# A change to a kernel

A Trainium2 kernel in raw Bass. Each change is traced through the code before it is run; then its result is given, and at the end why.

## The inputs

From the reference program:

~~~python
kernel_name = 'mk_xattn_seq_d1_seqx_r8_4beb77'
~~~

The reference program's inputs, by name, type and shape:

~~~text
x: float32 [16, 64, 128]
ctx_1024: float32 [16, 64, 128]
L0_xattn_sa_wq: float32 [128, 128]
L0_xattn_sa_bq: float32 [128]
L0_xattn_sa_wk: float32 [128, 128]
L0_xattn_sa_bk: float32 [128]
L0_xattn_sa_wv: float32 [128, 128]
L0_xattn_sa_bv: float32 [128]
L0_xattn_sa_wo: float32 [128, 128]
L0_xattn_sa_bo: float32 [128]
L0_xattn_ca_wq: float32 [128, 128]
L0_xattn_ca_bq: float32 [128]
L0_xattn_ca_wk: float32 [128, 128]
L0_xattn_ca_bk: float32 [128]
L0_xattn_ca_wv: float32 [128, 128]
L0_xattn_ca_bv: float32 [128]
L0_xattn_ca_wo: float32 [128, 128]
L0_xattn_ca_bo: float32 [128]
L0_xattn_ln1_g: float32 [128]
L0_xattn_ln1_b: float32 [128]
L0_xattn_ln2_g: float32 [128]
L0_xattn_ln2_b: float32 [128]
L0_xattn_ln3_g: float32 [128]
L0_xattn_ln3_b: float32 [128]
L0_xattn_router_w: float32 [128, 8]
L0_xattn_router_b: float32 [8]
L0_xattn_e_w1: float32 [8, 128, 512]
L0_xattn_e_b1: float32 [8, 512]
L0_xattn_e_w2: float32 [8, 512, 128]
L0_xattn_e_b2: float32 [8, 128]
~~~

## The kernel

This version passes the check below. Parts that the changes do not touch are left out, as marked.

~~~python
from contextlib import ExitStack
import concourse.bass as bass
from concourse import mybir
F32 = mybir.dt.float32
F32R = mybir.dt.float32r
BF16 = mybir.dt.bfloat16
ALU = mybir.AluOpType
ACT = mybir.ActivationFunctionType
AX = mybir.AxisListType
P = 128
D = 128
SEQ = 64
HEADS = 16
HD = D // HEADS
EPS = 1e-5
MASKED = -1e30
def build_decoder_layer(nc, x, ctx, sa, ca, ln, router_w, router_b, w1, b1, w2, b2, out):
    NSEQ = x.shape[0]
    TILES = NSEQ * SEQ // P
    UNITS = 2 * TILES
    E, _, FF = w1.shape
    FC = FF // P
    CH = 512
    CHUNKS = TILES * P // CH
    TPC = CH // P
    STEPS = CHUNKS * E
    SCALE = float(HD) ** -0.5
# ... lines 28 to 34 stand in the diff
    w1_v = w1.rearrange("e d f -> d e f")
    w2_v = w2.rearrange("e (k p) d -> p e k d", p=P)
    att = [sa, ca]
    with ExitStack() as stack:
        def sb(name, shape, dt=F32):
            return stack.enter_context(nc.sbuf_tensor(name, shape, dt))
        def ps(name, shape):
            return stack.enter_context(nc.psum_tensor(name, shape, F32))
        def sem(name):
            return stack.enter_context(nc.semaphore(name))
        scores_ps = ps("scores_ps", [P, 2, 2, 512])
        probsT_ps = ps("probsT_ps", [P, 2, 512])
        act_ps = ps("act_ps", [P, 512])
        dve_ps = ps("dve_ps", [P, 512])
        LOGITS = 256
# ... lines 50 to 54 left out
        NB1 = E * FC
        bias_rows = sb("bias_rows", [NB1 + E, D])
        bias_cols = sb("bias_cols", [P, NB1 + E])
        col = {n: sb(f"col_{n}", [D, 1]) for n in ["bq0", "bk0", "bq1", "bk1", "g0", "b0", "g1", "b1"]}
        bc = {n: sb(f"bc_{n}", [P, D]) for n in ["bv0", "bv1", "bo0", "bo1", "g0", "b0", "g2", "b2"]}
        rb_bc = sb("rb_bc", [P, E])
        rw_sb = sb("rw_sb", [D, E])
        select = sb("select", [2 * E, E, P], F32R)
        ident = sb("ident", [P, P])
# ... lines 64 to 67 left out
        rank = sb("rank", [P, E])
        w1_raw = sb("w1_raw", [D, 2, FF])
        w1_hi = sb("w1_hi", [D, E, FF], F32R)
        w1_lo = sb("w1_lo", [D, E, FF], F32R)
        y2T_hi = sb("y2T_hi", [P, TILES * P], F32R)
        y2T_lo = sb("y2T_lo", [P, TILES * P], F32R)
# ... lines 74 to 91 left out
        r_one = sb("r_one", [P, 8, TILES])
        gate = sb("gate", [P, TILES, E])
        gate_parts = sb("gate_parts", [P, TILES, 2, E], F32R)
# ... lines 95 to 102 left out
        h_hi, h_lo = (sb(n, [P, 2 * FC, CH], F32R) for n in ("h_hi", "h_lo"))
        gate_rows = sb("gate_rows", [2 * E, TILES * P], F32R)
        h_raw = probs[:].rearrange("p s (n t) -> p (s n) t", t=CH)
        acc = probsT[:, 0]
        term = probsT[:, 1].rearrange("p (n t) -> p n t", n=2)
        gate_all = yT[:, 0].rearrange("p (n t) -> p n t", n=2)[:, :, 0:CH]
        r_buf = vals[:, 0].rearrange("p t h v -> p (t h v)")[:, 0:9 * TILES * E].rearrange(
# ... lines 110 to 116 left out
        src_in = [[sem(f"src_in{a}{i}") for i in range(2)] for a in range(2)]
        w_in = {k: sem(f"w_in_{k[1]}{k[0]}") for k in wqkvo}
        col_in = {k: sem(f"col_in_{k}") for k in col if k[0:2] in ("bq", "bk")}
        bv_in = [sem(f"bv_in{a}") for a in range(2)]
        lnp_in, bo0_in, bias_in, small_in, bias_done = (
            sem("lnp_in"), sem("bo0_in"), sem("bias_in"), sem("small_in"), sem("bias_done"))
        biasT_ready = sem("biasT_ready")
        keys_in = [sem(f"keys_in{s}") for s in range(4)]
        w1_in = [sem(f"w1_in{e}") for e in range(E)]
        w2_in = [sem(f"w2_in{e}") for e in range(E)]
        zeroed, vals_zeroed = sem("zeroed"), [sem(f"vals_zeroed{a}") for a in range(2)]
        consts = sem("consts")
        pro_ready, pro_act, pro_dve = sem("pro_ready"), sem("pro_act"), sem("pro_dve")
        spread_act, spread_dve = sem("spread_act"), sem("spread_dve")
        q_ready, q_used = sem("q_ready"), sem("q_used")
        scores_ready, max_ready, shifted = sem("scores_ready"), sem("max_ready"), sem("shifted")
        probs_ready, probsT_ready, probsT_copied = sem("probs_ready"), sem("probsT_ready"), sem("probsT_copied")
        pv_ready, weighed_ready, weighedT_ready = sem("pv_ready"), sem("weighed_ready"), sem("weighedT_ready")
        rsum_ready, mixed_ready = sem("rsum_ready"), sem("mixed_ready")
        mixedT_ready, mixedT_used = sem("mixedT_ready"), sem("mixedT_used")
        proj_ready, summed_ready, stats_ready = sem("proj_ready"), sem("summed_ready"), sem("stats_ready")
        mv_ready, veps_ready, rstd_ready = sem("mv_ready"), sem("veps_ready"), sem("rstd_ready")
        xn_ready, xnT_ready, yT_ready = sem("xn_ready"), sem("xnT_ready"), sem("yT_ready")
# ... lines 140 to 147 stand in the diff
        gate_cast, select_ready, normed_ready, term_ready, accT_ready, accT_used = sem("gate_cast"), sem("select_ready"), sem("normed_ready"), sem("term_ready"), sem("accT_ready"), sem("accT_used")
        up_ready, gelu_ready, down_ready, acc_ready = sem("up_ready"), sem("gelu_ready"), sem("down_ready"), sem("acc_ready")
        l3chain, ve3_ready, rstd3_ready, y_ready, stored = (
            sem("l3chain"), sem("ve3_ready"), sem("rstd3_ready"), [sem(f"y_ready{p}") for p in range(CHUNKS + 1)], sem("stored"))
        chain_g = sem("chain_g")
# ... lines 153 to 156 left out
        OPENING = [n for n, o in enumerate(side) if o[4] is None]
        def side_bank(n):
            if side[n][4] is not None:
                return scores_ps[:, (side[n][4] + 1) % 2, 0, :]
            return scores_ps[:, n // 2, n % 2, :] if n < 4 else probsT_ps[:, n - 4, :]
# ... lines 162 to 164 left out
        def product(what, a, part):
            return next(n for n, o in enumerate(side) if o[:3] == (what, a, part))
        def side_of(rnd):
            return next((n for n, o in enumerate(side) if o[4] == rnd), None)
        B1_ROUND = TILES + 4
        ACT_HEADS = 6
        PARTS = [(c * TPC, TPC) for c in range(CHUNKS - 1)] + [(TILES - TPC, TPC // 2), (TILES - TPC // 2, TPC // 2)]
# ... lines 172 to 177 stand in the diff
            half = TILES // 2
            def column(n, v):
                return sp.dma_start(col[n][:], v.rearrange("(d a) -> d a", a=1))
            def load_w(a, n):
                sp.dma_start(wqkvo[a, n][:], att[a]["w" + n]).then_inc(w_in[a, n], 16)
            def load_src(a, i):
                dst, src = ((x_sb, x_tok), (ctx_sb, ctx_tok))[a]
                sp.dma_start(dst[:, i * half:(i + 1) * half, :], src[:, i * half:(i + 1) * half, :]).then_inc(src_in[a][i], 16)
# ... lines 186 to 199 left out
            def spread_keys(s):
# ... lines 201 to 204 left out
                if s >= 2:
                    sp.wait_ge(scores_ready, (s - 1) * TPC)
                for h in range(HEADS):
                    r = slice(h * HD, (h + 1) * HD)
# ... lines 209 to 247 left out
        def _(act):
# ... lines 249 to 260 left out
            def q_copy(u):
# ... lines 262 to 266 left out
                nc.scalar.activation(qT[:, u % 2, :], act_ps[:, 0:P], ACT.Identity,
                                     bias=col[f"bq{a}"][:]).then_inc(q_used, 1)
# ... lines 269 to 277 left out
            def mixedT_copy(t):
                u = t - 3
                if 0 <= u < UNITS:
                    act.wait_ge(mixedT_ready, u + 1)
                    if u >= 2:
                        act.wait_ge(proj_ready, u - 1)
                    nc.scalar.copy(mixedT[:, u % 2, :], act_ps[:, 0:P]).then_inc(mixedT_used, 1)
            def yT_copy(t):
                u = t - 4
                if u >= 0:
                    n, tile = u // TILES, u % TILES
                    act.wait_ge(xnT_ready, u + 1)
                    if u == 0:
                        act.wait_ge(lnp_in, 16 * 7)
                    nc.scalar.activation(yT[:, n, tile * P:(tile + 1) * P], act_ps[:, 0:P], ACT.Identity,
                                         bias=col[f"b{n}"][:], scale=col[f"g{n}"][:]).then_inc(yT_ready, 1)
            def weighed_copy(t):
                u = t - 2
                if 0 <= u < UNITS:
                    act.wait_ge(pv_ready, u + 1)
                    if u >= 2:
                        act.wait_ge(weighedT_ready, u - 1)
                    elif u == 0:
                        act.wait_ge(select_ready, 1)
                    nc.scalar.copy(weighed[:, u % 2, :], scores_ps[:, (t + 1) % 2, 1, :]).then_inc(weighed_ready, 1)
            def queries(t):
                if t + 1 < UNITS:
                    q_copy(t + 1)
                if t == B1_ROUND:
                    act.wait_ge(biasT_ready, 1)
                    nc.scalar.copy(bias_cols[:], act_ps[:, 128:128 + NB1 + E]).then_inc(bias_done, 1)
            def probsT_copy(t):
                u = t - 1
                if 0 <= u < UNITS:
                    if u >= 2:
                        act.wait_ge(pv_ready, u - 1)
                    for half in range(2):
                        act.wait_ge(probsT_ready, 2 * u + half + 1)
                        nc.scalar.copy(probsT[:, u % 2, half * 512:half * 512 + 512],
                                       probsT_ps[:, half, :]).then_inc(probsT_copied, 1)
# ... lines 318 to 320 left out
            def exponentials(t):
                if t < UNITS:
                    act.wait_ge(shifted, t + 1)
                    nc.scalar.activation(probs[:, t % 2, :], probs[:, t % 2, :], ACT.Exp,
                                         scale=SCALE).then_inc(probs_ready, 1)
            def w1_leading(t):
                e = t - 2
                if 0 <= e < E:
                    act.wait_ge(w1_in[e], 16)
                    nc.scalar.copy(w1_hi[:, e, :], w1_raw[:, e % 2, :]).then_inc(w1_hi_ready, 1)
                e = t - 3 * TPC
                if 0 <= e < E:
# ... lines 333 to 339 stand in the diff
                queries(t)
                probsT_copy(t)
# ... lines 342 to 379 stand in the diff
            src_sb = [x_sb, ctx_sb]
            def side_product(n):
                what, a, part, who, rnd = side[n]
                bank = side_bank(n)
                if what == "T":
                    pe.wait_ge(src_in[a][part], 16)
                    for j in range(4):
                        mm = nc.tensor.transpose(bank[:, j * P:(j + 1) * P], src_sb[a][:, part * 4 + j, :], ident[:])
                elif what == "K":
# ... lines 389 to 391 left out
                    mm = nc.tensor.matmul(bank, wqkvo[a, "k"][:], srcT[:, a, part * 512:part * 512 + 512],
                                          start=True, stop=True)
                else:
# ... lines 395 to 397 left out
                    for j in range(4):
                        b = part * 4 + j
                        for r in range(2):
                            mm = nc.tensor.matmul(bank[r * SEQ:(r + 1) * SEQ, j * D:(j + 1) * D],
                                                  srcT[:, a, b * SEQ:(b + 1) * SEQ], wqkvo[a, "v"][:],
                                                  start=True, stop=True)
                mm.then_inc(pro_ready, 1)
            def q_product(u):
# ... lines 406 to 412 left out
                else:
                    pe.wait_ge(yT_ready, tile + 1)
                    rhs = yT[:, 0, tile * P:(tile + 1) * P]
                nc.tensor.matmul(act_ps[:, 0:P], wqkvo[a, "q"][:], rhs, start=True, stop=True).then_inc(q_ready, 1)
# ... lines 417 to 423 left out
            def scores(t, half):
                if t >= UNITS:
                    return
                slot = t % 2
# ... lines 428 to 447 left out
                for b in range(2):
                    mm = nc.tensor.matmul(
# ... lines 450 to 454 left out
            def mixed_transpose(t):
                u, w = t - 4, t - 3
                if 0 <= w < UNITS:
                    pe.wait_ge(mixed_ready, w + 1)
                    if u - 1 >= 0:
                        pe.wait_ge(yT_ready, u)
                    nc.tensor.transpose(act_ps[:, 0:P], mixed[:, w % 2, :], ident[:]).then_inc(mixedT_ready, 1)
            def project(t):
                w = t - 3
                if 0 <= w < UNITS:
                    pe.wait_ge(mixedT_used, w + 1)
                    pe.wait_ge(w_in[w // TILES, "o"], 16)
                    nc.tensor.matmul(dve_ps[:, 0:D], mixedT[:, w % 2, :], wqkvo[w // TILES, "o"][:],
                                     start=True, stop=True).then_inc(proj_ready, 1)
            def xn_transpose(t):
                u = t - 4
                if u >= 0:
                    pe.wait_ge(xn_ready, u + 1)
                    nc.tensor.transpose(act_ps[:, 0:P], xn[:, u % 2, :], ident[:]).then_inc(xnT_ready, 1)
# ... lines 474 to 481 left out
            def weigh(t):
                v, other = t - 2, (t + 1) % 2
                if 0 <= v < UNITS:
                    a, tile = v // TILES, v % TILES
                    pe.wait_ge(probsT_copied, 2 * v + 2)
                    pe.wait_ge(pro_dve, read_count(product("V", a, tile // 2))[1])
                    pe.wait_ge(shifted, min(t, UNITS))
                    for hp in range(HP):
                        r = (hp % 2) * SEQ
                        mm = nc.tensor.matmul(
                            scores_ps[r:r + VW, other, 1, (hp // 2) * P:(hp // 2 + 1) * P],
                            vals[:, a, tile, hp, :], probsT[:, v % 2, hp * P:(hp + 1) * P], start=True, stop=True)
                    mm.then_inc(pv_ready, 1)
            def queries(t):
                u, w = t - 4, t - 3
                if t + 1 < UNITS:
                    if u >= 0:
                        pe.wait_ge(yT_ready, u + 1)
                    elif w >= 0:
                        pe.wait_ge(mixedT_used, w + 1)
                    if t == B1_ROUND:
                        pe.wait_ge(bias_in, 16 * 2)
                        nc.tensor.transpose(act_ps[:, 128:128 + NB1 + E], bias_rows[:],
                                            ident[0:NB1 + E, 0:NB1 + E]).then_inc(biasT_ready, 1)
                    q_product(t + 1)
            def probs_transpose(t):
                p = t - 1
                if 0 <= p < UNITS:
                    pe.wait_ge(probs_ready, p + 1)
                    for half in range(2):
                        if p >= 1:
                            pe.wait_ge(probsT_copied, 2 * p - 1 + half)
                        else:
                            pe.wait_ge(*read_count(OPENING[4 + half]))
                        for j in range(4):
                            hp = half * 4 + j
                            mm = nc.tensor.transpose(probsT_ps[:, half, j * P:(j + 1) * P],
                                                     probs[:, p % 2, hp * P:(hp + 1) * P], ident[:])
                        mm.then_inc(probsT_ready, 1)
            def logits(t):
                u = t - 4
                if u >= TILES:
                    tile = u % TILES
                    if u == TILES:
                        pe.wait_ge(small_in, 16 * 4)
                        pe.wait_ge(bias_done, 1)
                    pe.wait_ge(yT_ready, u + 1)
                    if t + 1 < UNITS:
# ... lines 530 to 536 stand in the diff
                if 0 <= v < UNITS:
                    pe.wait_ge(weighed_ready, v + 1)
                    if w >= 0:
                        pe.wait_ge(summed_ready, w + 1)
# ... lines 541 to 547 stand in the diff
                project(t)
                xn_transpose(t)
                side_stage(t)
# ... lines 551 to 572 stand in the diff
                if g >= 2:
                    pe.wait_ge(term_ready, g - 1)
                if g == E + 1:
                    pe.wait_ge(accT_used, 1)
                halves = 2 if g == STEPS - 1 else 1
                for half in range(halves):
                    t = slice(half * CH // 2, (half + 1) * CH // 2) if halves == 2 else slice(0, CH)
                    if half == 1:
                        pe.wait_ge(term_ready, g)
                    for k in range(FC):
                        n = g * FC + k
                        pe.wait_ge(h_lo_ready, n + 1)
                        for i, (w, h) in enumerate(((w2_hi, h_hi), (w2_lo, h_hi), (w2_hi, h_lo))):
# ... lines 586 to 596 stand in the diff
                i, n = PARTS[p]
                pe.wait_ge(acc_ready, {LATE: STEPS + 1, LATE - 1: STEPS}.get(p, (p + 1) * E))
                for j in range(n):
# ... lines 600 to 619 stand in the diff
            transpose_sum(2)
        @block.vector
        def _(dve):
            def side_read(n):
                what, a, part, who, _ = side[n]
# ... lines 625 to 632 left out
                for par in range(2):
                    r = slice(par * SEQ, (par + 1) * SEQ)
                    for b in range(2):
                        src = side_bank(n)[r, :].rearrange("p (t b h r d) -> p t b h r d", t=2, b=2, h=HP, r=2)[:, :, b, :, par, :]
                        bias = bc[f"bv{a}"][r, :].rearrange("p (h r d) -> p h r d", h=HP, r=2)[:, :, par, :]
                        bias = bias.unsqueeze(1).broadcast_to((SEQ, 2, HP, HD))
                        c = (b * 2 + par) * HD
                        ins = nc.vector.tensor_tensor(vals[r, a, part * 2:part * 2 + 2, :, c:c + HD], src, bias, ALU.add)
# ... lines 641 to 650 left out
            for h in range(ACT_HEADS, HEADS):
                nc.vector.tensor_scalar(keys_bd[:, 0, :, h, :], keysT[:, 0, 0:8, :], own_head[:, h:h + 1], None,
                                        ALU.mult).then_inc(spread_dve, 1)
            side_read(4)
            side_read(5)
            def residual(t):
                w = t - 3
                if 0 <= w < UNITS:
                    n, tile = w // TILES, w % TILES
                    dve.wait_ge(proj_ready, w + 1)
                    if w == 0:
                        dve.wait_ge(res0_ready, 1)
                    if n == 1:
                        dve.wait_ge(res_ready, tile + 1)
                    nc.vector.tensor_tensor(summed[:, w % 2, :], dve_ps[:, 0:D], res[:, n, tile, :],
                                            ALU.add).then_inc(summed_ready, 1)
                    dve.wait_ge(summed_ready, w + 1)
                    nc.vector.bn_stats(stats[:, w % 2, :], summed[:, w % 2, :]).then_inc(stats_ready, 1)
                    dve.wait_ge(stats_ready, w + 1)
                    nc.vector.bn_aggr(mv[:, w % 2, :], stats[:, w % 2, :]).then_inc(mv_ready, 1)
                    dve.wait_ge(mv_ready, w + 1)
                    nc.vector.tensor_scalar(veps[:, w % 2:w % 2 + 1], mv[:, w % 2, 1:2], EPS, None,
                                            ALU.add).then_inc(veps_ready, 1)
# ... lines 674 to 682 left out
            def shift(t):
                if t < UNITS:
# ... lines 685 to 687 left out
                    nc.vector.tensor_tensor(
                        probs[:, t % 2, :].rearrange("p (h k) -> p h k", k=SEQ),
                        scores_ps[:, t % 2].rearrange("p a (h k) -> p (a h) k", k=SEQ),
                        top[:, t % 2, :].unsqueeze(2).broadcast_to((P, HEADS, SEQ)), ALU.subtract).then_inc(shifted, 1)
            def normalise(t):
                w = t - 3
                if 0 <= w < UNITS:
                    dve.wait_ge(rstd_ready, w + 1)
                    if w >= 2:
                        dve.wait_ge(xnT_ready, w - 1)
                        dve.wait_ge(gx_ready, min(w - 1, TILES))
                    nc.vector.tensor_scalar(xn[:, w % 2, :], summed[:, w % 2, :], mv[:, w % 2, 0:1],
                                            rstd[:, w % 2:w % 2 + 1], ALU.subtract, ALU.mult).then_inc(xn_ready, 1)
            def mix(t):
                u = t - 2
                if 0 <= u < UNITS:
                    dve.wait_ge(weighedT_ready, u + 1)
                    wt = dve_ps[:].rearrange("p (h x) -> p h x", x=SEQ)
                    nc.vector.reciprocal(rsum[:, u % 2, :].rearrange("p (h r) -> p h r", r=2),
                                         wt[:, :, 4 * HD:4 * HD + 2]).then_inc(rsum_ready, 1)
                    dve.wait_ge(rsum_ready, u + 1)
                    if u >= 2:
                        dve.wait_ge(mixedT_ready, u - 1)
                    for b in range(2):
                        q = slice(b * SEQ, (b + 1) * SEQ)
                        ins = nc.vector.tensor_tensor(
                            mixed[q, u % 2, :].rearrange("p (h r d) -> p h r d", h=HP, r=2),
                            wt[q, :, b * 2 * HD:(b + 1) * 2 * HD].rearrange("p h (r d) -> p h r d", r=2),
# ... lines 716 to 722 stand in the diff
                shift(t)
                mix(t)
                if t == 1:
                    zero_vals(1)
                normalise(t)
            count = [0]
            def link(ins):
                count[0] += 1
# ... lines 731 to 780 stand in the diff
                halves = 2 if g == STEPS - 1 else 1
                if e > 0:
                    dve.wait_ge(acc_ready, g)
                for half in range(halves):
                    w = CH // halves
                    t = slice(half * w, (half + 1) * w)
                    tok = slice(c * CH + half * w, c * CH + (half + 1) * w)
                    dve.wait_ge(down_ready, g + half + 1)
                    nc.vector.scalar_tensor_tensor(term[:, g % 2, t], probsT_ps[:, (g + half) % 2, t],
                                                   bias_cols[:, NB1 + e:NB1 + e + 1], gate_all[:, g % 2, t],
                                                   ALU.add, ALU.mult).then_inc(term_ready, 1)
                    dve.wait_ge(term_ready, g + half + 1)
                    nc.vector.tensor_tensor(acc[:, tok], term[:, g % 2, t], (yT[:, 1] if e == 0 else acc)[:, tok],
                                            ALU.add).then_inc(acc_ready, 1)
# ... lines 795 to 798 left out
            def statistics(p):
# ... lines 800 to 812 left out
                nc.vector.tensor_scalar(ve3[:, i0:i0 + n], mv3[:, i0:i0 + n, 1], EPS, None, ALU.add).then_inc(ve3_ready, 1)
                return z
            def apply(p, z):
                i0, n = PARTS[p]
                s = slice(i0, i0 + n)
                dve.wait_ge(rstd3_ready, p + 1)
                for j in range(n):
                    nc.vector.tensor_scalar(normed[:, i0 + j, :], z[:, j, :], mv3[:, i0 + j, 0:1], rstd3[:, i0 + j:i0 + j + 1],
                                            ALU.subtract, ALU.mult).then_inc(normed_ready, 1)
                if p == LATE:
                    dve.wait_ge(normed_ready, i0 + n)
                    link3(nc.vector.tensor_tensor(normed[:, s], normed[:, s],
                                                  bc["g2"][:].unsqueeze(1).broadcast_to((P, n, D)), ALU.mult))
# ... lines 826 to 835 stand in the diff
                    apply(0, z0)
            add_expert(STEPS - 1)
            z1 = statistics(1)
            z2 = statistics(2)
            apply(1, z1)
            apply(2, z2)
        @block.gpsimd
        def _(pool):
            gc = [0]
            def link(ins):
                gc[0] += 1
                ins.then_inc(chain_g, 1)
                pool.wait_ge(chain_g, gc[0])
            link(nc.gpsimd.memset(own_head[:], 1.0))
            link(nc.gpsimd.affine_select(out=own_head[:], in_=own_head[:], compare_op=ALU.is_ge, fill=0.0, base=0,
# ... lines 851 to 854 left out
            link(nc.gpsimd.memset(ident[:], 0.0))
            nc.gpsimd.affine_select(out=ident[:], in_=ident[:], compare_op=ALU.not_equal, fill=1.0, base=0,
                                    pattern=[[-1, P]], channel_multiplier=1).then_inc(consts, 1)
            pool.wait_ge(consts, 2)
            nc.gpsimd.tensor_copy(ident_bf[:], ident[:]).then_inc(consts, 1)
            pool.wait_ge(consts, 3)
            link(nc.gpsimd.memset(mask_bf[:], 0.0))
# ... lines 862 to 870 left out
            pool.dma_start(bias_rows[0:NB1, :], b1.rearrange("e (k f) -> (e k) f", f=P)).then_inc(bias_in, 16)
# ... lines 872 to 963 left out
~~~

## The check

Each version is built for the chip and then run in the instruction-level simulator with its race detector on. The run must end, and the outputs must be finite and agree with the reference within bounds. A version can fail by a data race, a semaphore race, a deadlock, NaN or inf, wrong values, a read of memory that it has not written, or a refusal by the build. The simulator fills memory that was never written with NaN and refuses most reads of bytes that still belong to an earlier tile.

## Change 1, to the kernel above

~~~diff
--- before.py
+++ after.py
@@ -28,7 +28,6 @@
     HP = HEADS // 2
     SW = HEADS * SEQ
     SETW = 2 * TPC * SW
-    LAST = UNITS + 4
     x_tok = x.rearrange("(t b) s d -> (b s) t d", b=2)
     ctx_tok = ctx.rearrange("(t b) s d -> (b s) t d", b=2)
     out_tok = out.rearrange("(t b) s d -> (b s) t d", b=2)
@@ -140,8 +139,8 @@
         res0_ready, gx_ready, res_ready = sem("res0_ready"), sem("gx_ready"), sem("res_ready")
         w1_hi_ready, w1_lo_ready = sem("w1_hi_ready"), sem("w1_lo_ready")
         y2T_hi_ready, y2T_lo_ready = sem("y2T_hi_ready"), sem("y2T_lo_ready")
-        logits_ready, rchain, r_exp_in, r_exp = sem("logits_ready"), sem("rchain"), sem("r_exp_in"), sem("r_exp")
-        gate_ready, gate_parts_ready = sem("gate_ready"), sem("gate_parts_ready")
+        logits_ready, logits_used, rchain, r_exp_in, r_exp = sem("logits_ready"), sem("logits_used"), sem("rchain"), sem("r_exp_in"), sem("r_exp")
+        gate_parts_ready = sem("gate_parts_ready")
         gateT_ready, gate_rows_ready, gate_all_ready = sem("gateT_ready"), sem("gate_rows_ready"), sem("gate_all_ready")
         w2_hi_ready, w2_lo_ready, h_hi_ready, h_lo_ready = (
             sem("w2_hi_ready"), sem("w2_lo_ready"), sem("h_hi_ready"), sem("h_lo_ready"))
@@ -172,6 +171,10 @@
         LATE = len(PARTS) - 1
         def summed_bank(p):
             return probsT_ps[:, (E - 1) % 2, :] if p < LATE - 1 else scores_ps[:, 0, p - LATE + 1, :]
+        cast_bank = [dve_ps, act_ps]
+        def up_bank(n):
+            return scores_ps[:, n % 2, n % FC // 2, :]
+        EXP1_STEP, EXP2_STEP, ROWS_STEP = 2, 3, E - 2
         block = stack.enter_context(nc.Block())
         @block.sync
         def _(sp):
@@ -333,7 +336,7 @@
                     act.wait_ge(w2_in[e], 16)
                     act.wait_ge(scores_ready, 3 * TPC)
                     nc.scalar.copy(w2_hi[:, e].rearrange("p k d -> p (k d)"), w1_raw[:, e % 2, :]).then_inc(w2_hi_ready, 1)
-            for t in range(LAST):
+            for t in range(UNITS):
                 mixedT_copy(t)
                 yT_copy(t)
                 weighed_copy(t)
@@ -342,38 +345,70 @@
                 side_stage(t)
                 exponentials(t)
                 w1_leading(t)
-            act.wait_ge(r_exp_in, 1)
-            nc.scalar.activation(r_buf[:, 2], r_buf[:, 1], ACT.Exp).then_inc(r_exp, 1)
-            act.wait_ge(r_exp_in, 2)
-            nc.scalar.activation(r_one[:, 4], r_one[:, 3], ACT.Exp).then_inc(r_exp, 1)
-            def gelus(g):
-                e = g % E
-                for k in range(FC + 1):
-                    n = g * FC + k
-                    if k < FC:
-                        act.wait_ge(up_ready, n + 1)
-                        if n >= 4:
-                            act.wait_ge(h_lo_ready, n - 3)
-                        nc.scalar.activation(h_raw[:, n % 4, :], scores_ps[:, k // 2, k % 2, :],
-                                             ACT.Gelu, bias=bias_cols[:, e * FC + k:e * FC + k + 1]).then_inc(gelu_ready, 1)
-                    if k >= 1:
-                        act.wait_ge(gelu_ready, n)
-                        if g >= 2:
-                            act.wait_ge(down_ready, g - 1)
-                        nc.scalar.copy(h_hi[:, (n - 1) % (2 * FC), :], h_raw[:, (n - 1) % 4, :]).then_inc(h_hi_ready, 1)
+            def router_exp(c, i):
+                tiles = slice(c * TPC, (c + 1) * TPC)
+                act.wait_ge(r_exp_in, 2 * c + i + 1)
+                if i == 0:
+                    nc.scalar.activation(r_buf[:, 2, tiles], r_buf[:, 1, tiles], ACT.Exp).then_inc(r_exp, 1)
+                else:
+                    nc.scalar.activation(r_one[:, 4, tiles], r_one[:, 3, tiles], ACT.Exp).then_inc(r_exp, 1)
+            def leading(n):
+                act.wait_ge(gelu_ready, n + 1)
+                if n >= 2 * FC:
+                    act.wait_ge(down_ready, n // FC - 1)
+                nc.scalar.copy(h_hi[:, n % (2 * FC), :], h_raw[:, n % 4, :]).then_inc(h_hi_ready, 1)
+            def gelu(n):
+                act.wait_ge(up_ready, n + 1)
+                if n >= 4:
+                    act.wait_ge(h_lo_ready, n - 3)
+                i = n % NB1
+                nc.scalar.activation(h_raw[:, n % 4, :], up_bank(n), ACT.Gelu,
+                                     bias=bias_cols[:, i:i + 1]).then_inc(gelu_ready, 1)
+                if n >= 1:
+                    leading(n - 1)
             def gate_copy(g):
                 act.wait_ge(gate_cast, g + 1)
                 if g >= 2:
                     act.wait_ge(term_ready, g - 1)
-                nc.scalar.copy(gate_all[:, g % 2, :], (act_ps, dve_ps)[g % 2][:, :]).then_inc(gate_all_ready, 1)
-            for g in range(STEPS):
-                gelus(g)
-                if g >= 1:
-                    gate_copy(g - 1)
-                if g == 0:
-                    act.wait_ge(gateT_ready, 1)
-                    for c, bank in enumerate((act_ps, dve_ps)):
-                        nc.scalar.copy(gate_rows[:, c * CH:(c + 1) * CH], bank[0:2 * E, :]).then_inc(gate_rows_ready, 1)
+                nc.scalar.copy(gate_all[:, g % 2, :], cast_bank[g % 2][:, :]).then_inc(gate_all_ready, 1)
+            def rows_copy(c):
+                act.wait_ge(gateT_ready, c + 1)
+                nc.scalar.copy(gate_rows[:, c * CH:(c + 1) * CH], cast_bank[0][0:2 * E, :]).then_inc(gate_rows_ready, 1)
+            mixedT_copy(UNITS)
+            yT_copy(UNITS)
+            router_exp(0, 0)
+            probsT_copy(UNITS)
+            weighed_copy(UNITS)
+            w1_leading(UNITS)
+            router_exp(0, 1)
+            gelu(0)
+            mixedT_copy(UNITS + 1)
+            gelu(1)
+            yT_copy(UNITS + 1)
+            weighed_copy(UNITS + 1)
+            w1_leading(UNITS + 1)
+            gelu(2)
+            gelu(3)
+            mixedT_copy(UNITS + 2)
+            yT_copy(UNITS + 2)
+            rows_copy(0)
+            gelu(4)
+            w1_leading(UNITS + 2)
+            gelu(5)
+            gelu(6)
+            gelu(7)
+            gate_copy(0)
+            yT_copy(UNITS + 3)
+            w1_leading(UNITS + 3)
+            for g in range(2, STEPS):
+                for n in range(g * FC, (g + 1) * FC):
+                    gelu(n)
+                gate_copy(g - 1)
+                if g in (EXP1_STEP, EXP2_STEP):
+                    router_exp(1, int(g == EXP2_STEP))
+                if g == ROWS_STEP:
+                    rows_copy(1)
+            leading(STEPS * FC - 1)
             gate_copy(STEPS - 1)
         @block.tensor
         def _(pe):
@@ -530,7 +565,7 @@
                         pe.wait_ge(q_used, t + 2)
                     mm = nc.tensor.matmul(act_ps[:, LOGITS + tile * E:LOGITS + (tile + 1) * E],
                                           yT[:, 1, tile * P:(tile + 1) * P], rw_sb[:], start=True, stop=True)
-                    if tile == TILES - 1:
+                    if tile % TPC == TPC - 1:
                         mm.then_inc(logits_ready, 1)
             def weighed_transpose(t):
                 v, w = t - 2, t - 3
@@ -541,7 +576,7 @@
                     for r in range(4):
                         mm = nc.tensor.transpose(dve_ps[:, r * P:(r + 1) * P], weighed[:, v % 2, r * P:(r + 1) * P], ident[:])
                     mm.then_inc(weighedT_ready, 1)
-            for t in range(LAST):
+            for t in range(UNITS):
                 scores(t, 0)
                 mixed_transpose(t)
                 scores(t, 1)
@@ -551,22 +586,23 @@
                 weigh(t)
                 queries(t)
                 probs_transpose(t)
+                weighed_transpose(t)
                 logits(t)
-                weighed_transpose(t)
-            def up(g):
-                c, e = g // E, g % E
+            def up(n):
+                c, e, k = n // FC // E, n // FC % E, n % FC
                 pe.wait_ge(w1_lo_ready, e + 1)
                 pe.wait_ge(y2T_lo_ready, (c + 1) * TPC)
-                for k in range(FC):
-                    n = g * FC + k
-                    if g >= 1:
-                        pe.wait_ge(gelu_ready, n - FC + 1)
-                    o = scores_ps[:, k // 2, k % 2, :]
-                    f = slice(k * P, (k + 1) * P)
-                    tok = slice(c * CH, (c + 1) * CH)
-                    nc.tensor.matmul(o, w1_hi[:, e, f], y2T_hi[:, tok], start=True, stop=False)
-                    nc.tensor.matmul(o, w1_hi[:, e, f], y2T_lo[:, tok], start=False, stop=False)
-                    nc.tensor.matmul(o, w1_lo[:, e, f], y2T_hi[:, tok], start=False, stop=True).then_inc(up_ready, 1)
+                if n < 2:
+                    pe.wait_ge(shifted, UNITS - 1 + n)
+                elif n < 4:
+                    pe.wait_ge(weighed_ready, UNITS + 2 - n)
+                else:
+                    pe.wait_ge(gelu_ready, n - FC + 1)
+                f = slice(k * P, (k + 1) * P)
+                tok = slice(c * CH, (c + 1) * CH)
+                nc.tensor.matmul(up_bank(n), w1_hi[:, e, f], y2T_hi[:, tok], start=True, stop=False)
+                nc.tensor.matmul(up_bank(n), w1_hi[:, e, f], y2T_lo[:, tok], start=False, stop=False)
+                nc.tensor.matmul(up_bank(n), w1_lo[:, e, f], y2T_hi[:, tok], start=False, stop=True).then_inc(up_ready, 1)
             def down(g):
                 e = g % E
                 pe.wait_ge(w2_lo_ready, e + 1)
@@ -586,11 +622,16 @@
                             mm = nc.tensor.matmul(probsT_ps[:, (g + half) % 2, t], w[:, e, k, :], h[:, n % (2 * FC), t],
                                                   start=(k == 0 and i == 0), stop=(k == FC - 1 and i == 2))
                     mm.then_inc(down_ready, 1)
-            cast_bank = [act_ps, dve_ps]
             def cast_gate(g):
                 c, e = g // E, g % E
+                if g == 0:
+                    pe.wait_ge(select_ready, 1)
+                if g == 1:
+                    pe.wait_ge(yT_ready, UNITS)
+                    pe.wait_ge(logits_used, CHUNKS)
                 if g >= 2:
                     pe.wait_ge(gate_all_ready, g - 1)
+                pe.wait_ge(gate_rows_ready, c + 1)
                 nc.tensor.matmul(cast_bank[g % 2][:, :], select[:, e, :], gate_rows[:, c * CH:(c + 1) * CH],
                                  start=True, stop=True).then_inc(gate_cast, 1)
             def transpose_sum(p):
@@ -600,20 +641,55 @@
                     mm = nc.tensor.transpose(summed_bank(p)[:, j * P:(j + 1) * P],
                                              acc[:, (i + j) * P:(i + j + 1) * P], ident[:])
                 mm.then_inc(accT_ready, 1)
+            def gate_transpose(c):
+                pe.wait_ge(gate_parts_ready, 2 * (c + 1))
+                if c == 0:
+                    pe.wait_ge(summed_ready, UNITS)
+                else:
+                    pe.wait_ge(gate_all_ready, ROWS_STEP - 1)
+                for j in range(TPC):
+                    mm = nc.tensor.transpose(cast_bank[0][0:2 * E, j * P:(j + 1) * P],
+                                             gate_parts[:, c * TPC + j].bitcast(F32).rearrange("p n e -> p (n e)"), ident[:])
+                mm.then_inc(gateT_ready, 1)
+            pe.wait_ge(logits_used, 1)
+            mixed_transpose(UNITS)
             up(0)
-            pe.wait_ge(gate_parts_ready, 2)
-            for i in range(TILES):
-                mm = nc.tensor.transpose(cast_bank[i // TPC][0:2 * E, (i % TPC) * P:(i % TPC + 1) * P],
-                                         gate_parts[:, i].bitcast(F32).rearrange("p n e -> p (n e)"), ident[:])
-            mm.then_inc(gateT_ready, 1)
+            project(UNITS)
+            xn_transpose(UNITS)
+            probs_transpose(UNITS)
+            weigh(UNITS)
+            up(1)
+            logits(UNITS)
+            weighed_transpose(UNITS)
+            mixed_transpose(UNITS + 1)
+            project(UNITS + 1)
+            xn_transpose(UNITS + 1)
+            weigh(UNITS + 1)
+            logits(UNITS + 1)
+            weighed_transpose(UNITS + 1)
+            up(2)
+            up(3)
+            mixed_transpose(UNITS + 2)
+            up(4)
+            project(UNITS + 2)
+            xn_transpose(UNITS + 2)
+            up(5)
+            logits(UNITS + 2)
+            gate_transpose(0)
+            up(6)
+            up(7)
+            cast_gate(0)
+            xn_transpose(UNITS + 3)
+            logits(UNITS + 3)
             for g in range(1, STEPS + 1):
-                if g < STEPS:
-                    up(g)
-                if g == 1:
-                    pe.wait_ge(gate_rows_ready, CHUNKS)
-                    pe.wait_ge(select_ready, 1)
-                cast_gate(g - 1)
+                if 2 <= g < STEPS:
+                    for n in range(g * FC, (g + 1) * FC):
+                        up(n)
+                if g >= 2:
+                    cast_gate(g - 1)
                 down(g - 1)
+                if g == ROWS_STEP:
+                    gate_transpose(1)
                 if g == E + 1:
                     transpose_sum(0)
             transpose_sum(1)
@@ -716,7 +792,7 @@
                             rsum[q, u % 2, :].rearrange("p (h r) -> p h r", r=2).unsqueeze(3).broadcast_to((SEQ, HP, 2, HD)),
                             ALU.mult)
                     ins.then_inc(mixed_ready, 1)
-            for t in range(LAST):
+            for t in range(UNITS):
                 maximum(t)
                 residual(t)
                 side_stage(t)
@@ -731,50 +807,59 @@
                 ins.then_inc(rchain, 1)
                 dve.wait_ge(rchain, count[0])
             def over_experts(v):
-                return v.unsqueeze(2).broadcast_to((P, TILES, E))
-            lg, sh, ex, pr, key, pick1, left, pick2, tmp = (r_buf[:, i] for i in range(9))
-            lmax, lsum, m1, dif, e21, den, gate1, gate2 = (r_one[:, i] for i in range(8))
-            ranks = rank[:].unsqueeze(1).broadcast_to((P, TILES, E))
-            dve.wait_ge(logits_ready, 1)
-            dve.wait_ge(small_in, 16 * 4)
-            link(nc.vector.tensor_tensor(lg, act_ps[:, LOGITS:LOGITS + TILES * E].rearrange("p (t e) -> p t e", e=E),
-                                         rb_bc[:].unsqueeze(1).broadcast_to((P, TILES, E)), ALU.add))
-            link(nc.vector.tensor_reduce(lmax, lg, AX.X, ALU.max))
-            nc.vector.tensor_tensor(sh, lg, over_experts(lmax), ALU.subtract).then_inc(r_exp_in, 1)
-            dve.wait_ge(r_exp, 1)
-            link(nc.vector.tensor_reduce(lsum, ex, AX.X, ALU.add))
-            link(nc.vector.reciprocal(den, lsum))
-            link(nc.vector.tensor_tensor(pr, ex, over_experts(den), ALU.mult))
-            link(nc.vector.tensor_reduce(m1, pr, AX.X, ALU.max))
-            def pick(src, most, chosen):
-                link(nc.vector.tensor_tensor(key, src, over_experts(most), ALU.is_equal))
-                link(nc.vector.tensor_tensor(key, key, ranks, ALU.mult))
-                link(nc.vector.tensor_reduce(lmax, key, AX.X, ALU.max))
-                link(nc.vector.tensor_tensor(chosen, key, over_experts(lmax), ALU.is_equal))
-            pick(pr, m1, pick1)
-            link(nc.vector.scalar_tensor_tensor(left.rearrange("p t e -> p (t e)"), pick1.rearrange("p t e -> p (t e)"),
-                                                -2.0, pr.rearrange("p t e -> p (t e)"), ALU.mult, ALU.add))
-            link(nc.vector.tensor_reduce(lsum, left, AX.X, ALU.max))
-            nc.vector.tensor_tensor(dif, lsum, m1, ALU.subtract).then_inc(r_exp_in, 1)
-            pick(left, lsum, pick2)
-            dve.wait_ge(r_exp, 2)
-            link(nc.vector.tensor_scalar(den, e21, 1.0, None, ALU.add))
-            link(nc.vector.reciprocal(gate1, den))
-            link(nc.vector.tensor_tensor(gate2, gate1, e21, ALU.mult))
-            link(nc.vector.tensor_tensor(pick1, pick1, over_experts(gate1), ALU.mult))
-            link(nc.vector.tensor_tensor(tmp, pick2, over_experts(gate2), ALU.mult))
-            nc.vector.tensor_tensor(gate[:], pick1, tmp, ALU.add).then_inc(gate_ready, 1)
-            dve.wait_ge(gate_ready, 1)
-            nc.vector.tensor_copy(gate_parts[:, :, 0, :], gate[:]).then_inc(gate_parts_ready, 1)
-            dve.wait_ge(gate_parts_ready, 1)
-            nc.vector.tensor_tensor(gate_parts[:, :, 1, :], gate[:], gate_parts[:, :, 0, :].bitcast(F32),
-                                    ALU.subtract).then_inc(gate_parts_ready, 1)
-            def remainders(g):
-                for n in range(g * FC, (g + 1) * FC):
-                    dve.wait_ge(h_hi_ready, n + 1)
-                    slot = n % (2 * FC)
-                    nc.vector.tensor_tensor(h_lo[:, slot, :], h_raw[:, n % 4, :], h_hi[:, slot, :].bitcast(F32),
-                                            ALU.subtract).then_inc(h_lo_ready, 1)
+                return v.unsqueeze(2).broadcast_to((P, TPC, E))
+            def router_views(c):
+                t = slice(c * TPC, (c + 1) * TPC)
+                return [r_buf[:, i, t] for i in range(9)] + [r_one[:, i, t] for i in range(8)]
+            ranks = rank[:].unsqueeze(1).broadcast_to((P, TPC, E))
+            def router_logits(c):
+                lg, sh, ex, pr, key, pick1, left, pick2, tmp, lmax, lsum, m1, dif, e21, den, gate1, gate2 = router_views(c)
+                dve.wait_ge(logits_ready, c + 1)
+                dve.wait_ge(small_in, 16 * 4)
+                first = LOGITS + c * TPC * E
+                nc.vector.tensor_tensor(lg, act_ps[:, first:first + TPC * E].rearrange("p (t e) -> p t e", e=E),
+                                        rb_bc[:].unsqueeze(1).broadcast_to((P, TPC, E)), ALU.add).then_inc(logits_used, 1)
+                dve.wait_ge(logits_used, c + 1)
+                link(nc.vector.tensor_reduce(lmax, lg, AX.X, ALU.max))
+                nc.vector.tensor_tensor(sh, lg, over_experts(lmax), ALU.subtract).then_inc(r_exp_in, 1)
+            def router_picks(c):
+                lg, sh, ex, pr, key, pick1, left, pick2, tmp, lmax, lsum, m1, dif, e21, den, gate1, gate2 = router_views(c)
+                dve.wait_ge(r_exp, 2 * c + 1)
+                link(nc.vector.tensor_reduce(lsum, ex, AX.X, ALU.add))
+                link(nc.vector.reciprocal(den, lsum))
+                link(nc.vector.tensor_tensor(pr, ex, over_experts(den), ALU.mult))
+                link(nc.vector.tensor_reduce(m1, pr, AX.X, ALU.max))
+                def pick(src, most, chosen):
+                    link(nc.vector.tensor_tensor(key, src, over_experts(most), ALU.is_equal))
+                    link(nc.vector.tensor_tensor(key, key, ranks, ALU.mult))
+                    link(nc.vector.tensor_reduce(lmax, key, AX.X, ALU.max))
+                    link(nc.vector.tensor_tensor(chosen, key, over_experts(lmax), ALU.is_equal))
+                def flat(v):
+                    return v.rearrange("p t e -> p (t e)")
+                pick(pr, m1, pick1)
+                link(nc.vector.scalar_tensor_tensor(flat(left), flat(pick1), -2.0, flat(pr), ALU.mult, ALU.add))
+                link(nc.vector.tensor_reduce(lsum, left, AX.X, ALU.max))
+                nc.vector.tensor_tensor(dif, lsum, m1, ALU.subtract).then_inc(r_exp_in, 1)
+                pick(left, lsum, pick2)
+            def router_gates(c):
+                lg, sh, ex, pr, key, pick1, left, pick2, tmp, lmax, lsum, m1, dif, e21, den, gate1, gate2 = router_views(c)
+                t = slice(c * TPC, (c + 1) * TPC)
+                dve.wait_ge(r_exp, 2 * c + 2)
+                link(nc.vector.tensor_scalar(den, e21, 1.0, None, ALU.add))
+                link(nc.vector.reciprocal(gate1, den))
+                link(nc.vector.tensor_tensor(gate2, gate1, e21, ALU.mult))
+                link(nc.vector.tensor_tensor(pick1, pick1, over_experts(gate1), ALU.mult))
+                link(nc.vector.tensor_tensor(tmp, pick2, over_experts(gate2), ALU.mult))
+                link(nc.vector.tensor_tensor(gate[:, t], pick1, tmp, ALU.add))
+                nc.vector.tensor_copy(gate_parts[:, t, 0, :], gate[:, t]).then_inc(gate_parts_ready, 1)
+                dve.wait_ge(gate_parts_ready, 2 * c + 1)
+                nc.vector.tensor_tensor(gate_parts[:, t, 1, :], gate[:, t], gate_parts[:, t, 0, :].bitcast(F32),
+                                        ALU.subtract).then_inc(gate_parts_ready, 1)
+            def remainder(n):
+                dve.wait_ge(h_hi_ready, n + 1)
+                slot = n % (2 * FC)
+                nc.vector.tensor_tensor(h_lo[:, slot, :], h_raw[:, n % 4, :], h_hi[:, slot, :].bitcast(F32),
+                                        ALU.subtract).then_inc(h_lo_ready, 1)
             def add_expert(g):
                 c, e = g // E, g % E
                 dve.wait_ge(gate_all_ready, g + 1)
@@ -826,10 +911,36 @@
                     dve.wait_ge(l3chain, l3[0])
                     nc.vector.tensor_tensor(y3[:, s, :], normed[:, s],
                                             bc["b2"][:].unsqueeze(1).broadcast_to((P, n, D)), ALU.add).then_inc(y_ready[p], 1)
-            for g in range(STEPS):
-                remainders(g)
-                if g >= 1:
-                    add_expert(g - 1)
+            router_logits(0)
+            residual(UNITS)
+            router_picks(0)
+            normalise(UNITS)
+            mix(UNITS)
+            router_gates(0)
+            residual(UNITS + 1)
+            normalise(UNITS + 1)
+            mix(UNITS + 1)
+            remainder(0)
+            remainder(1)
+            residual(UNITS + 2)
+            remainder(2)
+            normalise(UNITS + 2)
+            remainder(3)
+            remainder(4)
+            remainder(5)
+            remainder(6)
+            remainder(7)
+            for g in range(1, STEPS):
+                if g >= 2:
+                    for n in range(g * FC, (g + 1) * FC):
+                        remainder(n)
+                add_expert(g - 1)
+                if g == 1:
+                    router_logits(1)
+                if g == EXP1_STEP:
+                    router_picks(1)
+                if g == EXP2_STEP:
+                    router_gates(1)
                 if g == E + 1:
                     z0 = statistics(0)
                 if g == E + 2:
~~~

### Trace

1. Hunks in order.
   - `LAST` goes; the four unit loops stop at `UNITS`.
   - `logits_used` is added and `gate_ready` dropped.
   - `cast_bank = [dve_ps, act_ps]` (swapped), `up_bank(n)` and `EXP1_STEP, EXP2_STEP, ROWS_STEP = 2, 3, E - 2` are added.
   - ACT: the drain rounds are unrolled among `gelu`, `router_exp`, `rows_copy`, `gate_copy`. Touches `h_raw` (probs), `gate_all` (yT[:,0]), `gate_rows`.
   - PE: `logits_ready` rises once per chunk; `weighed_transpose` precedes `logits`; `up` works per column block; `cast_gate` gains waits; `gate_transpose(c)` is new, on dve_ps.
   - DVE: the router is split per chunk; the drain is unrolled among the router pieces and `remainder`.

2. Sizes. TPC = 512/128 = 4. The second `w1_leading` branch has e = t - 12 and the old loop ended at UNITS+3. `PARTS`, `accT_used` and the two-bank loop fit CHUNKS = 2, so TILES = 8, UNITS = 16; t = 19 then gives e = 7, so E = 8. The old four-bank indexing gives FC = 4. Hence STEPS = 16, ROWS_STEP = 6.

3. Is any drain piece lost? PE needs mixed/project for t = 16..18, xn and logits for 16..19, weigh and weighed_transpose for 16, 17, probs_transpose for 16; all are called. ACT has mixedT 16..18, yT 16..19, weighed 16, 17, probsT 16, w1_leading 16..19. DVE has residual and normalise 16..18, mix 16, 17. The work in the dropped `side_stage` calls depends on `side`, which is left out.

4. Does `up_bank` meet live scores? n = 0 is [0,0], n = 1 is [1,0]: they wait `shifted` >= 15 and 16, the last reads of sets 0 and 1. `weigh(17)` writes `other` = 0, bank [0,1]; n = 2 takes that bank and waits `weighed_ready` >= 16. n = 3 takes [1,1] after `weigh(16)` and waits 15. From n = 4 on, `gelu_ready` >= n-3 covers the same bank four steps earlier. Closed.

5. Does `h_raw` overwrite probs early? Slots 0 and 1 are probs[:,0], unit 14, whose transposes ACT awaited in `probsT_copy(15)`. Slots 2 and 3 are probs[:,1], unit 15; `probsT_copy(16)` waits `probsT_ready` 32 ahead of `gelu(2)`. Closed by queue position.

6. `router_logits(0)` reads act_ps columns 256 up on DVE while PE and ACT share that bank. PE stops at `pe.wait_ge(logits_used, 1)` before `mixed_transpose(16)`, and ACT's next act_ps read needs `mixedT_ready` 14, issued after that. Chunk 1: `cast_gate(1)` waits `yT_ready` 16 and `logits_used` 2 before it fills act_ps. Both DVE reads are fenced.

7. Could the drain deadlock? `up(0)` needs `y2T_lo_ready` 4; its producer is left out. ACT `router_exp(0,1)` needs `r_exp_in` 2; DVE reaches it after `residual(16)`, which needs `proj_ready` 14, given after `mixedT_copy(16)`: met. `gate_transpose(0)` waits `summed_ready` 16; `residual(18)` follows `remainder(1)`, fed by `leading(1)` in `gelu(2)`: met. `gelu(7)` waits `h_lo_ready` 4, from `remainder(3)` after `leading(3)` in `gelu(4)`: met. DVE's `remainder(7)` needs `gelu(8)`, which needs `up(8)`, placed after `down(0)`, which needs only `h_lo_ready` 4. No cycle on the printed lines.

8. dve_ps, first use: `gate_transpose(0)` waits `summed_ready` 16 (last residual read), and `mix(17)` ended before `mixed_ready` 16. `rows_copy(0)` reads the bank. `cast_gate(0)` overwrites it and waits `gate_rows_ready, c + 1` = 1, exactly that copy. Closed for chunk 0.

9. dve_ps, second use. PE at g = 6 runs up(24..27), `cast_gate(5)` into act_ps, `down(5)`, then `gate_transpose(1)`. Its `gate_all_ready` >= 5 means `gate_copy(4)`, the last dve_ps reader, is done. `gate_parts_ready` 4 comes from `router_gates(1)` at DVE g = 3. So its write is safe. ACT at g = 6 runs gelu(24..27), `gate_copy(5)`, then `rows_copy(1)`, which waits `gateT_ready` 2 and reads `cast_bank[0][0:2 * E, :]`, i.e. dve_ps.

10. What is the next write into dve_ps? PE at g = 7 runs up(28..31), then `cast_gate(6)`: 6 % 2 = 0, dve_ps, all 128 partitions and 512 columns. Is it held behind `rows_copy(1)`? Its waits, in numbers:
   - `gate_all_ready, g - 1` = 5: `gate_copy(4)`, from ACT g = 5.
   - `gate_rows_ready, c + 1`: c = 6 // 8 = 0, so 1, met by `rows_copy(0)` long before.
   - through up(28..31): `gelu_ready` 25..28. 28 is `gelu(27)`, which ACT issues before `gate_copy(5)` and `rows_copy(1)`.
   - `w1_lo_ready` and `y2T_lo_ready` are old.
   - earlier, `down(5)` waits `h_lo_ready` 24 and `term_ready` 4; both precede.
   Nothing waits `gate_rows_ready` 2 or even `gate_all_ready` 6. `cast_gate(8)` is the first with c = 1, two steps later.

11. Does another path order them? After `gelu(27)` ACT still has `leading(26)`, `gate_copy(5)` and then `rows_copy(1)`. PE, released by the same `gelu_ready` 28, has only the three matmuls of `up(31)` before `cast_gate(6)`. So the write may land before or during the read. The Trainium skill's PSUM page says that a PE write and an ACT read in one bank and quadrant at once are a collision that the hardware does not arbitrate, and partitions 0..15 lie in the quadrant that the cast writes. If the cast wins, `gate_rows[:, 512:1024]` would also hold expert 6's broadcast gates. The suspicion stands.

12. Remaining places. `router_exp(1,0)` and `(1,1)` sit after r_exp_in 3 and 4, which DVE supplies at g = 1 and g = 2 without needing later ACT work. `gate_all` over yT[:,0] follows the last `q_product` on PE through `gate_cast`. term and acc over probsT follow `weigh(17)` on PE and `down_ready`. These hold.

13. Weighing: the unordered pair `rows_copy(1)` read against `cast_gate(6)` write on dve_ps is in the program on every schedule, so a race detector should report it; wrong gates for chunk 1 would be only its consequence. No earlier certain fault was found. The forecast is a data race.

Verdict before the run: it fails with a data race (chance of passing: 8 in 100).

### Result

The version failed with a data race.

~~~text
PsumBankConflict: PSUM bank conflict (core 0): Activation READ(dve_ps) and the earlier PE WRITE(dve_ps) both use PSUM bank 7, partitions 0-31, and nothing orders them: the earlier instruction is PE instruction #740 and engine Activation is only synchronized with PE instructions through #727.
Prior Instruction I-2235 :  PE Matmult wait:S[gate_rows_ready]>=1 out=[dt.float32@dve_ps_set:[[512, 128], [1, 512]]] in=[dt.float32r@gate_rows_set:[[1024, 16], [1, 512]], dt.float32r@select_set+768:[[1024, 16], [1, 128]]] start_tensor_calc=True stop_tensor_calc=True tile_size=(32, 128) tile_position=(0, 0)  update:S[gate_cast]++1
Current Instruction I-719 : ACT TensorCopy wait:S[gateT_ready]>=2 out=[dt.float32r@gate_rows_set+512:[[1024, 16], [1, 512]]] in=[dt.float32@dve_ps_set:[[512, 16], [1, 512]]]  update:S[gate_rows_ready]++1
~~~

## Trying a fix

Steps 10 and 11 found it: PE #740, with gate_rows_ready>=1 and select_set+768 (6 * 128, expert 6), is cast_gate(6); I-719, with gateT_ready>=2, is rows_copy(1). A repair must make the cast await gate_rows_ready 2; in cast_gate it guards just the overwriting.

~~~diff
--- before.py
+++ after.py
@@ -632,5 +632,5 @@
                 if g >= 2:
                     pe.wait_ge(gate_all_ready, g - 1)
-                pe.wait_ge(gate_rows_ready, c + 1)
+                pe.wait_ge(gate_rows_ready, CHUNKS if g >= ROWS_STEP else 1)
                 nc.tensor.matmul(cast_bank[g % 2][:, :], select[:, e, :], gate_rows[:, c * CH:(c + 1) * CH],
                                  start=True, stop=True).then_inc(gate_cast, 1)
~~~

cast_gate(6) now waits for rows_copy(1), so the bank is read before it is overwritten. The wait needs gelu(27), gate_copy(5) and gate_transpose(1), all supplied by PE at g = 6, so it closes no cycle. Casts 0 to 5 still wait for 1, casts from 8 on already waited for 2. A later fault that the conflict hid, perhaps on left-out lines, is the remaining risk; a pass is likely. Chance of passing: 89 in 100.

The patched version passed the check.

The run confirms that the one-line patch passes the check; the patched version was not run on a chip. It cures the fault: `cast_gate(6)` now follows `rows_copy(1)`. By ACT's queue order it then also follows `gate_copy(5)`, which reads the other bank. `cast_gate(7)` gains nothing further to wait for. In the forecast, "all supplied by PE at g = 6" is false of `gelu(27)` and `gate_copy(5)`: ACT issues both, and PE supplies `up(27)` and `cast_gate(5)`. Its "A repair must" is too strict: any order that puts the cast after the copy would do, and a wait for `gate_rows_ready` 2 is one way to get it.

## Why change 1 failed

The deciding rule, which the message states, is that two engines' accesses to one PSUM bank and the same partitions must be ordered.

The Trainium skill's PSUM page states that a TensorE write and a ScalarE read in one bank and quadrant at once raise `PSUM_COLLISION`, and that such a read can return wrong data. A chip has the same missing order; how often it would strike is not run.

Before the change, `pe.wait_ge(gate_rows_ready, CHUNKS)` stood before the first cast.

The trace in hindsight. The forecast was right. Steps 9 and 10 decided it, and step 11 holds.

Step 1 is false in "the four unit loops": the diff shortens three, on ACT, PE and DVE. Step 7 is false in saying that `down(0)` needs only `h_lo_ready` 4, because it also waits `w2_lo_ready` 1. Neither slip touches the verdict.

Step 7 rested on the left-out producer of `y2T_lo_ready`, and step 3 on the left-out `side`; the patched version, which differs from the failing one by one line, settles both for the simulator.

To carry over. When one up-front wait on a total is split into per-chunk counts, check each later writer of a shared buffer, such as a PSUM bank, against every earlier reader of it, not only against the data the writer itself needs.
